# A change to a kernel

A Trainium2 kernel in Tile. Each change is traced through the code before it is run; then its result is given, and at the end why.

## The inputs

From the reference program:

~~~python
kernel_name = 'mk_adj_resnorm_d2_adj_128_e95858'
def setup_inputs(seed: int = 0):
    np.random.seed(seed)
    _w = jnp.asarray
    def _rec_inputs():
        import jax
        import jax.numpy as jnp
        _gk = jax.random.key(seed)
        x = -0.000929 + 1 * jax.random.normal(jax.random.fold_in(_gk, 1), (3327, 128), jnp.float32)
        _w = (1.0 + jnp.arange(3327, dtype=jnp.float32)) ** -0.5
        _w = _w / _w.mean()
        _pij = jnp.clip(0.00480914 * _w[:, None] * _w[None, :], 0.0, 1.0)
        _a = jax.random.uniform(jax.random.fold_in(_gk, 2), (3327, 3327)) < _pij
        _a = jnp.logical_or(_a, jnp.eye(3327, dtype=bool))
        _af = _a.astype(jnp.float32)
        adj = _af
        return x, adj
    x, adj = _rec_inputs()
    def _L0_gnn_setup():
        import jax, jax.numpy as jnp
        import numpy as np
        N = 8192
        D = 128
        EDGE_P = 0.005
        key = jax.random.key(seed)
        kx, ka, kb = jax.random.split(key, 3)
        x = jax.random.normal(kx, (N, D), dtype=jnp.float32)
        adj = (jax.random.uniform(ka, (N, N)) < EDGE_P).astype(jnp.float32)
        adj = jnp.maximum(adj, jnp.eye(N, dtype=jnp.float32))
        beta = jax.random.uniform(kb, (1,), dtype=jnp.float32)
        return {'x': x, 'adj': adj, 'beta': beta}
    _L0_gnn_all = _L0_gnn_setup()
    _L0_gnn_in = {k: v for k, v in _L0_gnn_all.items() if k in ('beta', )}
    del _L0_gnn_all
    def _L1_gnn_setup():
        import jax, jax.numpy as jnp
        import numpy as np
        N = 1024
        D = 128
        H = 8
        key = jax.random.key(seed)
        ks = jax.random.split(key, 7)
        s = (D * H) ** (-0.5)
        return {'x': jax.random.normal(ks[0], (N, D), dtype=jnp.float32), 'spatial_encoding': jax.random.normal(ks[1], (N, N), dtype=jnp.float32), 'edge_encoding': jax.random.normal(ks[2], (N, N), dtype=jnp.float32), 'Wq': jax.random.normal(ks[3], (D * H, D), dtype=jnp.float32) * s, 'Wk': jax.random.normal(ks[4], (D * H, D), dtype=jnp.float32) * s, 'Wv': jax.random.normal(ks[5], (D * H, D), dtype=jnp.float32) * s, 'Wo': jax.random.normal(ks[6], (D, D * H), dtype=jnp.float32) * s}
    _L1_gnn_all = _L1_gnn_setup()
    _L1_gnn_in = {k: v for k, v in _L1_gnn_all.items() if k in ('Wq', 'Wk', 'Wv', 'Wo', )}
    del _L1_gnn_all
    return {
        "x": x,
        "adj": adj,
        "L0_gnn_beta": _L0_gnn_in["beta"],
        "L1_gnn_Wq": _L1_gnn_in["Wq"],
        "L1_gnn_Wk": _L1_gnn_in["Wk"],
        "L1_gnn_Wv": _L1_gnn_in["Wv"],
        "L1_gnn_Wo": _L1_gnn_in["Wo"],
    }
~~~

## The kernel

This version passes the check below.

~~~python
import math
from contextlib import ExitStack
import concourse.bass as bass
import concourse.tile as tile
from concourse import mybir
from concourse.bass import ds
from concourse.masks import make_identity
from concourse._compat import with_exitstack
F32 = mybir.dt.float32
F32R = mybir.dt.float32r
BF16 = mybir.dt.bfloat16
AF = mybir.ActivationFunctionType
ALU = mybir.AluOpType
AX = mybir.AxisListType
PSUM = bass.MemoryType.PSUM
DRAM = bass.MemoryType.DRAM
P = 128
N = 3327
T = 26
NP = P * T
D = 128
H = 8
C = D * H
HG = P // H
NG = D // HG
QT = 3
NB = (T + QT - 1) // QT
G4 = D // 4
KR = 4 * H
W = 416
PC = 2 * W
NPC = NP // PC
PAD = -1.0e20
BIG = 3.0e38
EPS = 1e-5
FULL = ((0, 112), (112, P - 1))
@with_exitstack
def gnn_two_layers(
    ctx: ExitStack,
    tc: tile.TileContext,
    x: bass.AP,
    adj: bass.AP,
    beta: bass.AP,
    wqT: bass.AP,
    wkT: bass.AP,
    wvT: bass.AP,
    woT: bass.AP,
    out: bass.AP,
):
    nc = tc.nc
    const = ctx.enter_context(tc.tile_pool(name="const", bufs=1))
    dram = ctx.enter_context(tc.tile_pool(name="dram", bufs=1, space=DRAM))
    small = ctx.enter_context(tc.tile_pool(name="small", bufs=4))
    ident = const.tile([P, P], F32, name="ident")
    make_identity(nc, ident)
    two = const.tile([P, P], BF16, name="two")
    nc.vector.tensor_scalar_mul(two, ident, 2.0)
    real = const.tile([P, 1], F32, name="real")
    nc.vector.tensor_scalar(real, ident[:, P - 1 : P], -1.0, 1.0, op0=ALU.mult, op1=ALU.add)
    q_s = dram.tile([NP, C], F32, name="q_s")
    k_s = dram.tile([NP, C], F32, name="k_s")
    v_s = dram.tile([NP, C], F32, name="v_s")
    o_s = dram.tile([NP, C], F32, name="o_s")
    qp_s = dram.tile([D, H, 2, NP], F32, name="qp_s")
    kp_s = dram.tile([D, H, 2, NP], F32, name="kp_s")
    vt_s = dram.tile([G4, P, 4, T, H + 1], F32, name="vt_s")
    aT_s = dram.tile([T, P, T, P], BF16, name="aT_s")
    x1_s = dram.tile([T, P, D], F32, name="x1_s")
    def node_rows(a: bass.AP, t: int, width: int, parts: int = P, first: int = 0):
        return bass.AP(
            tensor=a.tensor,
            offset=a.offset + (first * T + t) * width,
            ap=[[T * width, parts], [1, width]],
        )
    def node_parts():
        return [(slice(a, b), T * D) for a, b in FULL] + [(slice(P - 1, P), (T - 1) * D)]
    def node_blocks(a: bass.AP, part: slice, width: int):
        return bass.AP(
            tensor=a.tensor,
            offset=a.offset + part.start * T * D,
            ap=[[T * D, part.stop - part.start], [1, width]],
        )
    def heads(a: bass.AP):
        return bass.AP(
            tensor=a.tensor,
            offset=a.offset,
            ap=[[HG * N * H, NG], [T * H, P], [N * H, HG], [1, T * H]],
        )
    def load_adj(pool, t: int):
        raw = pool.tile([P, NP], F32, name="raw")
        nc.gpsimd.memset(raw[:, N:NP], PAD)
        if t < T - 1:
            nc.sync.dma_start(raw[:, :N], node_rows(adj, t, N))
        else:
            for a, b in FULL:
                nc.sync.dma_start(raw[a:b, :N], node_rows(adj, t, N, b - a, a))
            nc.sync.dma_start(raw[P - 1 : P, :N], node_rows(adj, t - 1, N, 1, P - 1))
        return raw
    def every(a: bass.AP, t: int):
        return a.rearrange("r (p t) -> r t p", t=T)[:, t, :]
    def layernorm(dst: bass.AP, src: bass.AP):
        stats = small.tile([P, T, nc.vector.BN_STATS_DIM], F32, name="ln_stats", bufs=1)
        mv = small.tile([P, T, nc.vector.BN_AGGR_DIM], F32, name="ln_mv", bufs=1)
        rstd = small.tile([P, T], F32, name="ln_rstd", bufs=1)
        for t in range(T):
            nc.vector.bn_stats(stats[:, t, :], src[:, t, :])
            nc.vector.bn_aggr(mv[:, t, :], stats[:, t, :])
        nc.vector.tensor_scalar(rstd, mv[:, :, 1], EPS, None, op0=ALU.add)
        nc.scalar.activation(rstd, rstd, AF.Sqrt)
        nc.vector.reciprocal(rstd, rstd)
        for t in range(T):
            nc.vector.tensor_scalar(
                dst[:, t, :],
                src[:, t, :],
                mv[:, t, 0:1],
                rstd[:, t : t + 1],
                op0=ALU.subtract,
                op1=ALU.mult,
            )
    def copy(i: int, dst: bass.AP, src: bass.AP):
        if i % 2:
            nc.scalar.copy(dst, src)
        else:
            nc.vector.tensor_copy(dst, src)
    def piece(a: bass.AP, j: int):
        return a[:, j * PC : (j + 1) * PC].rearrange("p (a b) -> p a b", a=2)
    def turn(ps, block, c: int):
        n = min(4, T - 4 * c)
        tp = ps.tile([P, 4, P], F32, name="tp")
        for i in range(n):
            nc.tensor.transpose(tp[:, i, :], block(4 * c + i), ident)
        return tp[:, :n, :], 4 * c, 4 * c + n
    NCH = (T + 3) // 4
    with ExitStack() as l0:
        big = l0.enter_context(tc.tile_pool(name="l0_big", bufs=1))
        adj_raw = l0.enter_context(tc.tile_pool(name="adj_raw", bufs=3))
        work = l0.enter_context(tc.tile_pool(name="l0_work", bufs=2))
        one_n = l0.enter_context(tc.tile_pool(name="l0_n", bufs=1))
        ptp = l0.enter_context(tc.tile_pool(name="l0_pt", bufs=2))
        ps_sc = l0.enter_context(tc.tile_pool(name="l0_sc", bufs=2, space=PSUM))
        ps_tp = l0.enter_context(tc.tile_pool(name="l0_tp", bufs=2, space=PSUM))
        ps_x = l0.enter_context(tc.tile_pool(name="l0_x", bufs=1, space=PSUM))
        def score_piece(lhsT, rhs, j):
            sc = ps_sc.tile([P, 2, 512], F32, name="sc")
            for i in range(2):
                c = j * PC + i * W
                nc.tensor.matmul(sc[:, i, :W], lhsT, rhs[:, c : c + W], start=True, stop=True)
            return sc[:, :, :W]
        class Tile0:
            pass
        tiles = [Tile0() for _ in range(T)]
        half = NP // 2
        def load(t: int):
            u = tiles[t]
            u.raw = load_adj(adj_raw, t)
            u.xr = ptp.tile([P, D], F32, name="xr", bufs=5)
            if t < T - 1:
                nc.sync.dma_start(u.xr, node_rows(x, t, D))
            else:
                nc.gpsimd.memset(u.xr, 0.0)
                nc.sync.dma_start(u.xr[: P - 1], node_rows(x, t, D, P - 1))
        def adj_chunk(t: int, c: int):
            u = tiles[t]
            if c == 0:
                u.aT = ptp.tile([P, T, P], BF16, name="aT", bufs=1)
            tp, a, b = turn(ps_tp, lambda k: every(u.raw, k), c)
            nc.scalar.copy(u.aT[:, a:b, :], tp)
            if c == NCH - 1:
                nc.sync.dma_start(aT_s[t], u.aT)
        def mask(t: int):
            u = tiles[t]
            nc.scalar.activation(u.raw, u.raw, AF.Identity, bias=minus, scale=1.0e9)
        def inverse_log(t: int):
            u = tiles[t]
            u.y = work.tile([P, NP], F32, name="y")
            nc.scalar.activation(u.y, norm_k, AF.Ln, bias=norm_c[:, t : t + 1])
        def part_of(i: int):
            return slice(i * half, (i + 1) * half)
        def inverse_exp(t: int, i: int):
            y = tiles[t].y[:, part_of(i)]
            nc.scalar.activation(y, y, AF.Exp, scale=-1.0)
        def inverse_product(t: int, i: int):
            u = tiles[t]
            if i == 0:
                u.n = one_n.tile([P, NP], F32, name="n")
            h = part_of(i)
            nc.vector.scalar_tensor_tensor(
                u.n[:, h], norm_k[:, h], norm_c[:, t : t + 1], u.y[:, h], op0=ALU.add, op1=ALU.mult
            )
        def inverse_newton(t: int, i: int):
            u = tiles[t]
            y = u.y[:, part_of(i)]
            nc.vector.scalar_tensor_tensor(
                y, u.n[:, part_of(i)], -2.0, y, op0=ALU.add, op1=ALU.mult
            )
        def scores(t: int, j: int):
            u = tiles[t]
            if j == 0:
                u.s = work.tile([P, NP], F32, name="s")
                u.mn = small.tile([P, NPC], F32, name="mn")
            sc = score_piece(every(xT, t), xT, j)
            nc.vector.scalar_tensor_tensor(
                piece(u.s, j), sc, by_q[:, t : t + 1], piece(u.y, j), op0=ALU.mult, op1=ALU.mult
            )
            nc.vector.tensor_tensor_reduce(
                out=piece(u.s, j),
                in0=piece(u.s, j),
                in1=piece(u.raw, j),
                scale=-1.0,
                scalar=BIG if j == 0 else u.mn[:, j - 1 : j],
                op0=ALU.add,
                op1=ALU.min,
                accum_out=u.mn[:, j : j + 1],
            )
        def weights(t: int, i: int):
            u = tiles[t]
            if i == 0:
                u.den = small.tile([P, 2], F32, name="den0")
            part = u.s[:, part_of(i)]
            nc.scalar.activation(
                part, part, AF.Exp, bias=u.mn[:, NPC - 1 : NPC], scale=-1.0,
                accum_out=u.den[:, i : i + 1],
            )
        def turn_weights(t: int, c: int):
            u = tiles[t]
            if c == 0:
                u.pts = {}
            tp, a, b = turn(ps_tp, lambda k: u.s[:, k * P : (k + 1) * P], c)
            u.pts[c] = ptp.tile([P, 4, P], F32, name="pt")[:, : b - a, :], a, b
            if c in (3, 5):
                nc.scalar.copy(u.pts[c][0], tp)
            else:
                nc.vector.tensor_copy(u.pts[c][0], tp)
        def weigh0(t: int, c: int):
            u = tiles[t]
            if c == 0:
                u.acc = ps_x.tile([P, 512], F32, name="acc0")[:, :D]
            pt, a, b = u.pts.pop(c)
            for k in range(a, b):
                nc.tensor.matmul(
                    u.acc, pt[:, k - a, :], xn[:, k, :], start=(k == 0), stop=(k == T - 1)
                )
        def norm_begin(t: int):
            u = tiles[t]
            rden = small.tile([P, 1], F32, name="rden0")
            nc.vector.tensor_reduce(rden, u.den, axis=AX.X, op=ALU.add)
            nc.vector.reciprocal(rden, rden)
            u.hid = small.tile([P, D], F32, name="hid")
            nc.vector.scalar_tensor_tensor(u.hid, u.acc, rden, u.xr, op0=ALU.mult, op1=ALU.add)
            stats = small.tile([P, nc.vector.BN_STATS_DIM], F32, name="stats0")
            u.mv = small.tile([P, nc.vector.BN_AGGR_DIM], F32, name="mv0")
            nc.vector.bn_stats(stats, u.hid)
            nc.vector.bn_aggr(u.mv, stats)
            u.var = small.tile([P, 1], F32, name="var0")
            nc.vector.tensor_scalar(u.var, u.mv[:, 1:2], EPS, None, op0=ALU.add)
        def norm_root(t: int):
            u = tiles[t]
            u.r = small.tile([P, 1], F32, name="r0")
            nc.scalar.activation(u.r, u.var, AF.Ln)
            nc.scalar.activation(u.r, u.r, AF.Exp, scale=-0.5)
        def norm_end(t: int):
            u = tiles[t]
            w = small.tile([P, 1], F32, name="w0")
            nc.vector.tensor_mul(w, u.r, u.r)
            nc.vector.tensor_mul(w, w, u.var)
            nc.vector.tensor_scalar(w, w, -0.5, 1.5, op0=ALU.mult, op1=ALU.add)
            nc.vector.tensor_mul(u.r, u.r, w)
            u.x1 = ptp.tile([P, D], F32, name="x1")
            nc.vector.tensor_scalar(
                u.x1, u.hid, u.mv[:, 0:1], u.r, op0=ALU.subtract, op1=ALU.mult
            )
            nc.sync.dma_start(x1_s[t], u.x1)
        def project_turn(t: int):
            u = tiles[t]
            tp = ps_x.tile([P, 512], F32, name="pq")
            nc.tensor.transpose(tp[:, :P], u.x1, ident)
            u.x1T = ptp.tile([P, P], F32, name="x1T")
            nc.scalar.copy(u.x1T, tp[:, :P])
        def project(t: int, k: int):
            u = tiles[t]
            n, i = divmod(k, 2)
            if i == 0:
                u.row = ptp.tile([P, C], F32, name="row")
            cols = slice(i * 512, (i + 1) * 512)
            pq = ps_x.tile([P, 512], F32, name="pq")
            nc.tensor.matmul(pq, u.x1T, ws[n][:, cols], start=True, stop=True)
            nc.scalar.activation(
                u.row[:, cols], pq, AF.Copy, scale=float(D) ** -0.5 if n == 0 else 1.0
            )
            if i == 1:
                nc.sync.dma_start(node_rows((q_s, k_s, v_s)[n], t, C), u.row)
        with tc.manual_schedule(
            engines={
                mybir.EngineType.PE,
                mybir.EngineType.Activation,
                mybir.EngineType.DVE,
                mybir.EngineType.Pool,
            }
        ):
            xn = big.tile([P, T, D], F32, name="xn")
            nc.gpsimd.memset(xn[:, T - 1, :], 0.0)
            w = (T - 1) * P
            nc.sync.dma_start(xn[:, : T - 1, :], x[:w].rearrange("(t p) d -> p t d", p=P))
            nc.sync.dma_start(xn[: N - w, T - 1, :], x[w:])
            xs = work.tile([P, T, D], F32, name="s")
            nc.gpsimd.memset(xs[:, T - 1, :], 0.0)
            xf = xs.rearrange("p t d -> p (t d)")
            for part, width in node_parts():
                nc.sync.dma_start(xf[part, :width], node_blocks(x, part, width))
            nbeta = const.tile([P, 1], F32, name="nbeta")
            nc.sync.dma_start(
                nbeta, bass.AP(tensor=beta.tensor, offset=beta.offset, ap=[[0, P], [1, 1]])
            )
            ones = const.tile([P, P], F32, name="ones")
            nc.gpsimd.memset(ones, 1.0)
            minus = const.tile([P, 1], F32, name="minus")
            nc.gpsimd.memset(minus, -1.0e9)
            for t in range(3):
                load(t)
            ws = []
            for name, wT in (("wq", wqT), ("wk", wkT), ("wv", wvT)):
                wt = big.tile([P, C], F32, name=name)
                nc.sync.dma_start(wt, wT)
                ws.append(wt)
            nc.gpsimd.tensor_mul(xs, xs, xs)
            norm_q = const.tile([P, T], F32, name="norm_q")
            nc.vector.reduce_sum(norm_q, xs, axis=AX.X)
            nc.scalar.activation(norm_q, norm_q, AF.Sqrt)
            nc.vector.tensor_scalar_max(norm_q, norm_q, 1e-20)
            by_q = const.tile([P, T], F32, name="by_q")
            nc.vector.reciprocal(by_q, norm_q)
            norm_c = const.tile([P, T], F32, name="norm_c")
            nc.vector.tensor_scalar_mul(norm_c, by_q, 1e-7)
            nc.vector.tensor_scalar(by_q, by_q, nbeta, -1.0, op0=ALU.mult, op1=ALU.mult)
            xT = big.tile([P, NP], F32, name="xT")
            sqT = work.tile([P, NP], F32, name="s")
            for c in range(NCH):
                tp, a, b = turn(ps_tp, lambda t: xn[:, t, :], c)
                cols = slice(a * P, b * P)
                tp = tp.rearrange("p t k -> p (t k)")
                copy(c, xT[:, cols], tp)
                nc.gpsimd.tensor_mul(sqT[:, cols], xT[:, cols], xT[:, cols])
            norm_k = big.tile([P, NP], F32, name="norm_k")
            for j in range(NPC):
                nc.scalar.activation(piece(norm_k, j), score_piece(ones, sqT, j), AF.Sqrt)
            nc.scalar.preload_act_table_set("natural_log_exp_and_others")
            for t in range(-2, T + 3):
                def there(n: int):
                    return 0 <= n < T
                for k in range(8):
                    if k == 0 and there(t - 3):
                        project(t - 3, 5)
                    if k == 0 and there(t - 2):
                        norm_begin(t - 2)
                    if k == 0 and there(t - 1):
                        weights(t - 1, 0)
                        weights(t - 1, 1)
                    if k == 0 and there(t - 2):
                        norm_root(t - 2)
                    if there(t):
                        for i in {0: (0, 1), 2: (2,), 4: (3,)}.get(k, ()):
                            scores(t, i)
                    if k == 0 and there(t + 1):
                        inverse_log(t + 1)
                        inverse_exp(t + 1, 0)
                        inverse_exp(t + 1, 1)
                        mask(t + 1)
                    if k == 1 and there(t - 2):
                        norm_end(t - 2)
                    if k > 0 and there(t - 1):
                        turn_weights(t - 1, k - 1)
                        if k > 1:
                            weigh0(t - 1, k - 2)
                    if k == 3 and there(t - 2):
                        project_turn(t - 2)
                    if there(t + 1):
                        for step, i in {
                            3: ((inverse_product, 0),),
                            4: ((inverse_newton, 0),),
                            5: ((inverse_product, 1),),
                            6: ((inverse_newton, 1),),
                        }.get(k, ()):
                            step(t + 1, i)
                    if there(t + 2):
                        for i in {4: (0, 1), 5: (2, 3), 6: (4, 5), 7: (6,)}.get(k, ()):
                            adj_chunk(t + 2, i)
                    if k == 5 and there(t + 3) and t >= 0:
                        load(t + 3)
                    if k > 2 and there(t - 2):
                        project(t - 2, k - 3)
                if there(t - 1):
                    weigh0(t - 1, NCH - 1)
    with ExitStack() as at:
        keys = at.enter_context(tc.tile_pool(name="at_k", bufs=3))
        fix = at.enter_context(tc.tile_pool(name="at_fix", bufs=1))
        sm = at.enter_context(tc.tile_pool(name="at_sm", bufs=2))
        ps_m = at.enter_context(tc.tile_pool(name="at_m", bufs=1, space=PSUM))
        QB = QT * P
        AHEAD, LAG = 7, 2
        parts = []
        for i in range(2):
            three = sm.tile([P, QT, 4, 32], BF16, name=f"parts{i}", bufs=1)
            nc.vector.memset(three, 0.0)
            parts.append(three)
        aT = fix.tile([P, T, QB], BF16, name="aT1")
        eT = fix.tile([P, T, QB], F32, name="eT1")
        units = [(b, g) for b in range(NB) for g in range(G4)]
        NU = len(units)
        def width(b):
            return min(QT, T - b * QT) * P
        def load_adj_tile(b, j):
            w = width(b)
            nc.sync.dma_start(
                aT[:, j, :w].rearrange("p (q n) -> p q n", n=P),
                aT_s[b * QT : b * QT + w // P, :, j].rearrange("q p n -> p q n"),
            )
        def exp_adj_tile(b, j):
            w = width(b)
            nc.scalar.activation(eT[:, j, :w], aT[:, j, :w], AF.Exp, scale=2.0)
        class Unit:
            pass
        def load_unit(i):
            b, g = units[i]
            u = Unit()
            u.i, u.b, u.g = i, b, g
            u.nq = width(b)
            u.nt = u.nq // P
            u.kx = keys.tile([P, NP], F32R, name="kx")
            u.qx = keys.tile([P, QB], F32R, name="qx")
            kx, qx = u.kx.bitcast(F32), u.qx.bitcast(F32)
            for c in range(2):
                nc.sync.dma_start(
                    kx.rearrange("(y c) n -> c y n", c=2)[c],
                    kp_s[4 * g : 4 * g + 4].rearrange("d f r n -> (d f r) n"),
                )
                for r in range(2):
                    nc.sync.dma_start(
                        qx.rearrange("(y r c) n -> r c y n", r=2, c=2)[r, c, :, : u.nq],
                        qp_s[4 * g : 4 * g + 4, :, c, b * QB : b * QB + u.nq].rearrange(
                            "d f n -> (d f) n"
                        ),
                    )
            u.vt = keys.tile([P, 4, T, H + 1], F32, name="vt")
            nc.sync.dma_start(u.vt, vt_s[g])
            if g % 2 == 0:
                load_unit.mx = sm.tile([P, 2, 4, QT, 7], F32, name="mx")
            u.mx_both = load_unit.mx
            u.mx = u.mx_both[:, g % 2]
            u.cx = sm.tile([P, QB], BF16, name="cx")
            return u
        def rows(a):
            return slice(32 * a, 32 * a + KR)
        def max_steps(u, w):
            if width(units[u][0]) == 2 * P:
                full = [((q,), c) for q in range(2) for c in range(6)] + [((0, 1), 6)]
                pairs = [x for v in (u, w) for k in full for x in ((v, (2, 3), *k), None)]
                ones = [(v, (a,), *k) for v in (u, w) for k in full for a in range(2)]
                return list(zip(pairs, ones))
            full = [((q,), c) for q in range(3) for c in range(6)]
            left = ((0, 1), 6)
            def one(v, hs, ks):
                return [(v, (a,), *k) for k in ks for a in hs]
            lo, hi = (0, 1), (2, 3)
            pairs = [(u, lo, *k) for k in full[:12]] + [(u, lo, (2,), 6)]
            ones = one(u, hi, full[13:] + [left]) + one(u, lo, full[12:] + [left])
            pairs += [(u, hi, *k) for k in full[:13]] + [(u, hi, (2,), 6)]
            pairs += [(w, hi, *k) for k in full[:12]]
            ones += one(w, lo, full[13:] + [left])
            pairs += [(w, lo, *k) for k in full[:13]]
            ones += one(w, hi, full[12:] + [left])
            assert len(pairs) == len(ones) == 2 * T
            return list(zip(pairs, ones))
        def max_product(u, dst, a, q, c):
            k0, k1 = (c * 512, c * 512 + 512) if c < 6 else (3072, NP)
            nc.tensor.matmul(
                dst,
                u.qx[rows(a), q * P : (q + 1) * P],
                u.kx[rows(a), k0:k1],
                start=True,
                stop=True,
            )
        def max_pair(i, hs, qs, c):
            u = us[i]
            m = ps_m.tile([P, 2, 512], F32, name="m2")
            h = slice(hs[0], hs[1] + 1)
            if c < 6:
                for k, a in enumerate(hs):
                    max_product(u, m[:, k], a, qs[0], c)
                nc.vector.tensor_reduce(u.mx[:, h, qs[0], c], m, axis=AX.X, op=ALU.max)
                return
            if len(qs) == 2:
                parts_of, dst = [(u, q) for q in qs], u.mx[:, h, qs[0] : qs[1] + 1, c]
            else:
                both = (u, us[i + 1])
                parts_of = [(v, qs[0]) for v in both]
                dst = u.mx_both[:, :, h, qs[0], c].rearrange("p v h -> p h v")
            for x, (v, q) in enumerate(parts_of):
                for k, a in enumerate(hs):
                    max_product(v, m[:, k, x * 256 : (x + 1) * 256], a, q, c)
            nc.vector.tensor_reduce(
                dst, m.rearrange("p a (x k) -> p a x k", x=2), axis=AX.X, op=ALU.max
            )
        def max_single(i, hs, qs, c):
            u = us[i]
            m = ps_m.tile([P, 512], F32, name="m1")
            a = hs[0]
            if c < 6:
                max_product(u, m, a, qs[0], c)
                nc.vector.tensor_reduce(u.mx[:, a, qs[0], c : c + 1], m, axis=AX.X, op=ALU.max)
            else:
                for i, q in enumerate(qs):
                    max_product(u, m[:, i * 256 : (i + 1) * 256], a, q, c)
                nc.vector.tensor_reduce(
                    u.mx[:, a, qs[0] : qs[1] + 1, c],
                    m.rearrange("p (q k) -> p q k", q=2),
                    axis=AX.X,
                    op=ALU.max,
                )
        def shift_parts(u):
            neg = sm.tile([P, 4, QT], F32, name="neg")
            nc.vector.tensor_reduce(
                neg[:, :, : u.nt], u.mx[:, :, : u.nt], axis=AX.X, op=ALU.max, negate=True
            )
            neg = neg[:, :, : u.nt]
            t = parts[u.i % 2].rearrange("p q h x -> p h q x")[:, :, : u.nt]
            rest = sm.tile([P, 4, QT], F32, name="rest")
            rest = rest[:, :, : u.nt]
            nc.gpsimd.tensor_copy(t[:, :, :, 0], neg)
            nc.gpsimd.tensor_tensor(rest, neg, t[:, :, :, 0], ALU.subtract)
            nc.gpsimd.tensor_copy(t[:, :, :, 1], rest)
            nc.gpsimd.tensor_tensor(t[:, :, :, 2], rest, t[:, :, :, 1], ALU.subtract)
        def shift_turn(u, q, dst, start):
            for h in range(4):
                r = slice(32 * h, 32 * h + 32)
                nc.tensor.matmul(
                    dst[r],
                    parts[u.i % 2][:, q, h],
                    unit,
                    start=start,
                    stop=True,
                    tile_position=(0, 32 * h),
                    skip_group_check=True,
                )
        def add_adj(e, u, j):
            for c in range(4):
                r = slice(32 * c, 32 * c + 32)
                nc.tensor.matmul(
                    e[r, : u.nq],
                    two[:, r],
                    aT[:, j, : u.nq],
                    start=False,
                    stop=True,
                    tile_position=(0, 32 * c),
                    skip_group_check=True,
                )
        def shifts(u, es, hs):
            for e, a in zip(es, hs):
                r = slice(32 * a, 32 * a + 3)
                nc.tensor.matmul(
                    e[:, : u.nq], one[r], u.cx[r, : u.nq], start=True, stop=False, skip_group_check=True
                )
        def scores(u, j, es, hs, stop):
            for e, a in zip(es, hs):
                nc.tensor.matmul(
                    e[:, : u.nq],
                    u.kx[rows(a), j * P : (j + 1) * P],
                    u.qx[rows(a), : u.nq],
                    start=False,
                    stop=stop,
                    skip_group_check=True,
                )
        def weigh(u, j, pts):
            for h in range(4):
                nc.tensor.matmul(
                    acc[32 * h : 32 * h + H + 1, : u.nq],
                    u.vt[:, h, j],
                    pts[h // 2][:, h % 2, : u.nq],
                    start=(j == 0),
                    stop=(j == T - 1),
                    tile_position=(0, 32 * h),
                )
        def take(u):
            u.ot = sm.tile([P, QB], F32, name="ot")
            nc.scalar.copy(u.ot[:, : u.nq], acc[:, : u.nq])
        def values_turn(u, dst, start):
            for q in range(u.nt):
                for c in range(4):
                    k = q * P + 32 * c
                    nc.tensor.matmul(
                        dst[32 * c : 32 * c + 32, 36 * q : 36 * q + 36],
                        u.ot[:, k : k + 32],
                        nine.rearrange("p h r -> p (h r)"),
                        start=start,
                        stop=True,
                        tile_position=(0, 32 * c),
                        skip_group_check=True,
                    )
        def finish(u, src):
            of = sm.tile([P, QT, 4, H + 1], F32, name="of")
            nc.scalar.copy(of[:, : u.nt].rearrange("p q h r -> p (q h r)"), src[:, : 36 * u.nt])
            by = of.rearrange("p q h r -> p h q r")[:, :, : u.nt]
            ob = sm.tile([P, 4, QT, H], F32, name="ob")
            rec = sm.tile([P, 4, QT], F32, name="rec")
            nc.vector.reciprocal(rec[:, :, : u.nt], by[:, :, :, H])
            nc.gpsimd.tensor_tensor(
                ob[:, :, : u.nt],
                by[:, :, :, :H],
                rec[:, :, : u.nt].unsqueeze(3).to_broadcast([P, 4, u.nt, H]),
                ALU.mult,
            )
            dst = bass.AP(
                tensor=o_s.tensor,
                offset=o_s.offset + 4 * u.g * N * H + u.b * QT * H,
                ap=[[T * H, P], [N * H, 4], [1, u.nt * H]],
            )
            src = ob.rearrange("p h q f -> p h (q f)")
            if u.b < NB - 1:
                nc.sync.dma_start(dst, src)
            else:
                for a, b in FULL:
                    nc.sync.dma_start(dst[a:b], src[a:b, :, : u.nt * H])
                w = (u.nt - 1) * H
                nc.sync.dma_start(dst[P - 1 : P, :, :w], src[P - 1 : P, :, :w])
        with tc.manual_schedule(
            engines={
                mybir.EngineType.PE,
                mybir.EngineType.Activation,
                mybir.EngineType.DVE,
                mybir.EngineType.Pool,
            }
        ):
            us = {}
            steps = {}
            def max_step(k):
                i, j = divmod(k, 2 * T)
                if 2 * i >= NU:
                    return None
                if j == 0:
                    steps[i] = max_steps(2 * i, 2 * i + 1)
                return steps[i][j]
            def first_max(k):
                pair, single = max_step(k)
                max_pair(*pair)
                max_single(*single)
                if k == T:
                    shift_parts(us[0])
            with ExitStack() as pr:
                work = pr.enter_context(tc.tile_pool(name="pr_work", bufs=2))
                ps_tp = pr.enter_context(tc.tile_pool(name="pr_tp", bufs=4, space=PSUM))
                def prepare(g, src, dst):
                    nat = work.tile([P, HG, T * H], F32, name="nat")
                    nc.sync.dma_start(nat, heads(src)[g])
                    by_t = work.tile([P, T, P], F32, name="by_t", bufs=1)
                    nc.gpsimd.tensor_copy(
                        by_t.rearrange("p t (g h) -> p g t h", h=H),
                        nat.rearrange("p g (t h) -> p g t h", h=H),
                    )
                    for c in range(NCH):
                        tp, a, b = turn(ps_tp, lambda t: by_t[:, t], c)
                        tp = tp.rearrange("p t k -> p (t k)")
                        cols = slice(a * P, b * P)
                        n = (b - a) * P
                        high = work.tile([P, 512], F32R, name="high", bufs=4)[:, :n]
                        low = work.tile([P, 512], F32R, name="low", bufs=4)[:, :n]
                        nc.scalar.copy(high, tp)
                        nc.vector.tensor_sub(low, tp, high.bitcast(F32))
                        for i, part in enumerate((high, low)):
                            if b == T:
                                nc.vector.tensor_copy(
                                    part[:, n - 1 : n], part[:, n - 1 - P : n - P].bitcast(F32)
                                )
                            nc.sync.dma_start(
                                dst[g * HG : (g + 1) * HG, :, i, cols].rearrange(
                                    "d f n -> (d f) n"
                                ),
                                part.bitcast(F32),
                            )
                def prepare_values(g):
                    nat = work.tile([P, HG, T * H], F32, name="nat")
                    nc.sync.dma_start(nat, heads(v_s)[g])
                    for q in range(HG // 4):
                        vals = work.tile([P, 4, T, H + 1], F32, name="vals")
                        nc.gpsimd.memset(vals[:, :, :, H : H + 1], 1.0)
                        nc.gpsimd.tensor_copy(
                            vals[:, :, :, :H],
                            nat[:, 4 * q : 4 * q + 4].rearrange("p g (t h) -> p g t h", h=H),
                        )
                        nc.vector.tensor_scalar_mul(vals[:, :, T - 1], vals[:, :, T - 1], real)
                        nc.sync.dma_start(vt_s[4 * g + q], vals)
                k = 0
                for g in range(NG):
                    for src, dst in ((k_s, kp_s), (q_s, qp_s)):
                        prepare(g, src, dst)
                        for _ in range(3 if g > 1 else 0):
                            if k < T + AHEAD:
                                first_max(k)
                                k += 1
                    prepare_values(g)
                    if g == 0:
                        us[0], us[1] = load_unit(0), load_unit(1)
                        for j in range(T):
                            load_adj_tile(0, j)
                    if 0 < g < 5:
                        for j in range(7 * (g - 1), min(7 * g, T)):
                            exp_adj_tile(0, j)
                while k < T + AHEAD:
                    first_max(k)
                    k += 1
            pp = at.enter_context(tc.tile_pool(name="at_p", bufs=4))
            ps_a = at.enter_context(tc.tile_pool(name="at_a", bufs=2, space=PSUM))
            ps_b = at.enter_context(tc.tile_pool(name="at_b", bufs=1, space=PSUM))
            ps_o = at.enter_context(tc.tile_pool(name="at_o", bufs=1, space=PSUM))
            acc = ps_o.tile([P, 512], F32, name="acc")
            nc.vector.memset(acc, 0.0)
            one = fix.tile([P, P], BF16, name="one")
            nc.vector.tensor_copy(one, ones)
            unit = fix.tile([P, P], BF16, name="unit")
            nc.vector.tensor_copy(unit, ident)
            nine = fix.tile([P, 4, H + 1], F32, name="nine")
            nc.vector.tensor_copy(
                nine, ident.rearrange("p (h x) -> p h x", h=4)[:, :, : H + 1]
            )
            def new_a():
                return [ps_a.tile([P, 512], F32, name="ea") for _ in range(2)]
            e = ps_b.tile([P, 2, 512], F32, name="eb")
            for q in range(QT):
                shift_turn(us[0], q, e[:, 0, q * P : (q + 1) * P], True)
            nc.scalar.copy(us[0].cx, e[:, 0, :QB])
            todo = []
            turn = []
            done = None
            for s in range(NU * T + LAG):
                i, j = divmod(s, T)
                u = us.get(i)
                if u is not None:
                    if j == 2 and i + 2 < NU:
                        us[i + 2] = load_unit(i + 2)
                    k = s + T + AHEAD
                    pair, single = max_step(k) or (None, None)
                    early = pair is not None and pair[1] == (0, 1)
                    e_b = ps_b.tile([P, 2, 512], F32, name="eb")
                    b01 = [e_b[:, x] for x in range(2)]
                    shifts(u, b01, (2, 3))
                    if early:
                        max_pair(*pair)
                    elif single is not None:
                        max_single(*single)
                    scores(u, j, b01, (2, 3), True)
                    pt_b = pp.tile([P, 2, QB], F32, name="pb")
                    nc.scalar.activation(pt_b[:, :, : u.nq], e_b[:, :, : u.nq], AF.Exp)
                    nc.gpsimd.tensor_tensor(
                        pt_b[:, :, : u.nq],
                        pt_b[:, :, : u.nq],
                        eT[:, j, : u.nq].unsqueeze(1).to_broadcast([P, 2, u.nq]),
                        ALU.mult,
                    )
                    e_a = new_a()
                    if early:
                        max_single(*single)
                    elif pair is not None:
                        max_pair(*pair)
                    shifts(u, e_a, (0, 1))
                    scores(u, j, e_a, (0, 1), False)
                    free = e_a[0][:, QB:]
                    x = us.get(i + 1)
                    copies = []
                    q = j - (T - 4)
                    if x is not None and 0 <= q < x.nt:
                        shift_turn(x, q, free, False)
                        copies.append(
                            lambda: nc.scalar.copy(x.cx[:, q * P : (q + 1) * P], free)
                        )
                    if j == T - 6 and done is not None:
                        values_turn(done, free, False)
                        copies.append(lambda: finish(done, free))
                    pt_a = pp.tile([P, 2, QB], F32, name="pa")
                    for h, e in enumerate(e_a):
                        add_adj(e, u, j)
                    for h, e in enumerate(e_a):
                        nc.scalar.activation(pt_a[:, h, : u.nq], e[:, : u.nq], AF.Exp)
                    for f in copies:
                        f()
                    todo.append((u, j, (pt_a, pt_b)))
                    if k % (2 * T) in (T, 2 * T - 1):
                        v = us.get(k // (2 * T) * 2 + (k % (2 * T) > T))
                        if v is not None:
                            shift_parts(v)
                if s >= LAG:
                    w = todo.pop(0)
                    weigh(*w)
                    if w[1] == T - 1:
                        take(w[0])
                        done = us.pop(w[0].i)
                if turn and turn[0][0] <= s:
                    exp_adj_tile(*turn.pop(0)[1:])
                if u is not None and i + 1 < NU and units[i + 1][0] != u.b:
                    load_adj_tile(u.b + 1, j)
                    turn.append((s + 5, u.b + 1, j))
            e = ps_b.tile([P, 2, 512], F32, name="eb")
            values_turn(done, e[:, 0], True)
            finish(done, e[:, 0])
    with ExitStack() as fi:
        big = fi.enter_context(tc.tile_pool(name="fi_big", bufs=1))
        work = fi.enter_context(tc.tile_pool(name="fi_work", bufs=3))
        ps = fi.enter_context(tc.tile_pool(name="fi_ps", bufs=2, space=PSUM))
        ps_tp = fi.enter_context(tc.tile_pool(name="fi_tp", bufs=2, space=PSUM))
        wo = big.tile([P, H, D], F32, name="wo")
        nc.sync.dma_start(wo, woT.rearrange("(m p) c -> p m c", p=P))
        hid = big.tile([P, T, D], F32, name="hid1")
        for t in range(T):
            row = work.tile([P, C], F32, name="orow")
            if t < T - 1:
                nc.sync.dma_start(row, node_rows(o_s, t, C))
            else:
                for a, b in FULL:
                    nc.sync.dma_start(row[a:b], node_rows(o_s, t, C, b - a, a))
                nc.sync.dma_start(row[P - 1 : P], node_rows(o_s, t - 1, C, 1, P - 1))
            x1 = work.tile([P, D], F32, name="x1r")
            nc.sync.dma_start(x1, x1_s[t])
            oT = work.tile([P, H, P], F32, name="oT")
            for half_i in range(2):
                tp = ps_tp.tile([P, 4, P], F32, name="otp")
                for i in range(4):
                    m = 4 * half_i + i
                    nc.tensor.transpose(tp[:, i, :], row[:, m * P : (m + 1) * P], ident)
                copy(half_i, oT[:, 4 * half_i : 4 * half_i + 4, :], tp)
            pp = ps.tile([P, D], F32, name="pp")
            for m in range(H):
                nc.tensor.matmul(pp, oT[:, m, :], wo[:, m, :], start=(m == 0), stop=(m == H - 1))
            nc.vector.tensor_add(hid[:, t, :], pp, x1)
        res = big.tile([P, T, D], F32, name="res")
        layernorm(res, hid)
        rf = res.rearrange("p t d -> p (t d)")
        for part, width in node_parts():
            nc.sync.dma_start(node_blocks(out, part, width), rf[part, :width])
_OUT = ((N, D), "float32")
def kernel(x, adj, L0_gnn_beta, L1_gnn_Wq, L1_gnn_Wk, L1_gnn_Wv, L1_gnn_Wo):
    import numpy as np
    import concourse.bacc as bacc
    from concourse.bass_utils import run_bass_kernel_spmd
    given = {
        "x": x,
        "adj": adj,
        "beta": L0_gnn_beta,
        "wqT": np.asarray(L1_gnn_Wq).T,
        "wkT": np.asarray(L1_gnn_Wk).T,
        "wvT": np.asarray(L1_gnn_Wv).T,
        "woT": np.asarray(L1_gnn_Wo).T,
    }
    nc = bacc.Bacc("TRN2", target_bir_lowering=False, num_devices=1)
    arrays, args = {}, []
    for name, a in given.items():
        a = np.ascontiguousarray(a)
        arrays[f"in_{name}_dram"] = a
        args.append(
            nc.dram_tensor(
                f"in_{name}_dram", a.shape, mybir.dt.from_np(a.dtype), kind="ExternalInput"
            ).ap()
        )
    shape, dtype = _OUT
    args.append(
        nc.dram_tensor("out_0_dram", shape, mybir.dt.from_np(np.dtype(dtype)), kind="ExternalOutput").ap()
    )
    with tile.TileContext(nc) as tc:
        gnn_two_layers(tc, *args)
    r = run_bass_kernel_spmd(nc, [arrays], core_ids=[0])
    return r.results[0]["out_0_dram"]
~~~

## The check

Each version is built for the chip and then run in the instruction-level simulator with its race detector on. The run must end, and the outputs must be finite and agree with the reference within bounds. A version can fail by a data race, a semaphore race, a deadlock, NaN or inf, wrong values, a read of memory that it has not written, or a refusal by the build. The simulator fills memory that was never written with NaN and refuses most reads of bytes that still belong to an earlier tile. Tile gives a tile its slot at its first write; tiles of one tag take their slots in the order in which the code first writes them, while other ready work may be reordered; a deadlock over slots is found when the kernel is built. The race detector takes semaphore waits and drains, with what follows from them, as order. Queue order serves between TensorE's matmuls and transposes, except in the row-tile case below; on another engine it does not order a compute instruction's write after an earlier compute instruction's read, whatever the distance. It also counts as data races, when nothing orders them, two engines on one PSUM bank and 32-partition quadrant, reads included; two matmuls from different row tiles of one tiling mode into one bank and quadrant; and two Pool instructions in which different Q7 cores both read or both write the same 16 partitions, the cores being counted from each operand's start partition. A wait on an engine's compute instruction covers its earlier compute instructions. Most reads of SBUF or PSUM bytes last written under another tensor's name are refused, padding included.

## Change 1, to the kernel above

~~~diff
--- before.py
+++ after.py
@@ -55,6 +55,8 @@
     make_identity(nc, ident)
     two = const.tile([P, P], BF16, name="two")
     nc.vector.tensor_scalar_mul(two, ident, 2.0)
+    unit = const.tile([P, P], BF16, name="unit")
+    nc.vector.tensor_copy(unit, ident)
     real = const.tile([P, 1], F32, name="real")
     nc.vector.tensor_scalar(real, ident[:, P - 1 : P], -1.0, 1.0, op0=ALU.mult, op1=ALU.add)
     q_s = dram.tile([NP, C], F32, name="q_s")
@@ -86,16 +88,14 @@
             offset=a.offset,
             ap=[[HG * N * H, NG], [T * H, P], [N * H, HG], [1, T * H]],
         )
-    def load_adj(pool, t: int):
-        raw = pool.tile([P, NP], F32, name="raw")
+    def load_adj(raw, engine, t: int):
         nc.gpsimd.memset(raw[:, N:NP], PAD)
         if t < T - 1:
-            nc.sync.dma_start(raw[:, :N], node_rows(adj, t, N))
+            engine.dma_start(raw[:, :N], node_rows(adj, t, N))
         else:
             for a, b in FULL:
-                nc.sync.dma_start(raw[a:b, :N], node_rows(adj, t, N, b - a, a))
-            nc.sync.dma_start(raw[P - 1 : P, :N], node_rows(adj, t - 1, N, 1, P - 1))
-        return raw
+                engine.dma_start(raw[a:b, :N], node_rows(adj, t, N, b - a, a))
+            engine.dma_start(raw[P - 1 : P, :N], node_rows(adj, t - 1, N, 1, P - 1))
     def every(a: bass.AP, t: int):
         return a.rearrange("r (p t) -> r t p", t=T)[:, t, :]
     def layernorm(dst: bass.AP, src: bass.AP):
@@ -152,19 +152,27 @@
         half = NP // 2
         def load(t: int):
             u = tiles[t]
-            u.raw = load_adj(adj_raw, t)
+            u.raw = adj_raw.tile([P, NP], F32, name="raw")
+            load_adj(u.raw, nc.sync, t)
             u.xr = ptp.tile([P, D], F32, name="xr", bufs=5)
             if t < T - 1:
                 nc.sync.dma_start(u.xr, node_rows(x, t, D))
             else:
                 nc.gpsimd.memset(u.xr, 0.0)
                 nc.sync.dma_start(u.xr[: P - 1], node_rows(x, t, D, P - 1))
+        def load_bits(t: int):
+            u = tiles[t]
+            u.bits = adj_raw.tile([P, NP], BF16, name="bits", bufs=2)
+            load_adj(u.bits, nc.gpsimd, t)
         def adj_chunk(t: int, c: int):
             u = tiles[t]
             if c == 0:
                 u.aT = ptp.tile([P, T, P], BF16, name="aT", bufs=1)
-            tp, a, b = turn(ps_tp, lambda k: every(u.raw, k), c)
-            nc.scalar.copy(u.aT[:, a:b, :], tp)
+            a, b = 4 * c, min(4 * c + 4, T)
+            tp = ps_tp.tile([P, 4, P], F32, name="tp")
+            for k in range(a, b):
+                nc.tensor.matmul(tp[:, k - a], every(u.bits, k), unit, start=True, stop=True)
+            nc.scalar.copy(u.aT[:, a:b, :], tp[:, : b - a])
             if c == NCH - 1:
                 nc.sync.dma_start(aT_s[t], u.aT)
         def mask(t: int):
@@ -317,6 +325,8 @@
             nc.gpsimd.memset(minus, -1.0e9)
             for t in range(3):
                 load(t)
+            for t in range(2):
+                load_bits(t)
             ws = []
             for name, wT in (("wq", wqT), ("wk", wkT), ("wv", wvT)):
                 wt = big.tile([P, C], F32, name=name)
@@ -390,6 +400,8 @@
                         project(t - 2, k - 3)
                 if there(t - 1):
                     weigh0(t - 1, NCH - 1)
+                if there(t + 4) and t + 4 > 1:
+                    load_bits(t + 4)
     with ExitStack() as at:
         keys = at.enter_context(tc.tile_pool(name="at_k", bufs=3))
         fix = at.enter_context(tc.tile_pool(name="at_fix", bufs=1))
@@ -714,8 +726,6 @@
             nc.vector.memset(acc, 0.0)
             one = fix.tile([P, P], BF16, name="one")
             nc.vector.tensor_copy(one, ones)
-            unit = fix.tile([P, P], BF16, name="unit")
-            nc.vector.tensor_copy(unit, ident)
             nine = fix.tile([P, 4, H + 1], F32, name="nine")
             nc.vector.tensor_copy(
                 nine, ident.rearrange("p (h x) -> p h x", h=4)[:, :, : H + 1]
@@ -755,11 +765,11 @@
                         ALU.mult,
                     )
                     e_a = new_a()
+                    shifts(u, e_a, (0, 1))
                     if early:
                         max_single(*single)
                     elif pair is not None:
                         max_pair(*pair)
-                    shifts(u, e_a, (0, 1))
                     scores(u, j, e_a, (0, 1), False)
                     free = e_a[0][:, QB:]
                     x = us.get(i + 1)
~~~

### Trace

1. Hunks in order.
 - `unit` becomes a `const` tile, BF16 [128,128], written by VectorE from `ident`.
 - `load_adj` takes the destination and the DMA engine instead of allocating `raw`.
 - `load` allocates `raw` (tag `raw`, 3 slots). New `load_bits` allocates `bits`, BF16 [128,3328], `bufs=2` in `adj_raw`, loaded through `nc.gpsimd`.
 - `adj_chunk` replaces the `turn` of `raw` by matmuls of `bits` against `unit` into PSUM tag `tp`.
 - Prologue: `load_bits(0)` and `load_bits(1)`. Loop end: `load_bits(t + 4)`.
 - The later `unit` in pool `fix` goes away.
 - Attention loop: `shifts(u, e_a, (0, 1))` moves ahead of the max products.

2. `unit`. Readers are `adj_chunk` and `shift_turn`. Both find the name in the enclosing function, and the one assignment now stands before both. `nc.vector.tensor_copy(unit, ident)` follows `make_identity(nc, ident)`, and `const` stays open to the end, so no other tensor takes those bytes. Values 0 and 1 are exact in BF16. Closed.

3. Space in the first layer, bytes per partition, with small tiles rounded to 32:
 - const: 512+256+256+512 for the matrices, 3×32 and 3×128 for vectors and norms, 2016.
 - small: nine tags, 768×4 = 3072, plus layernorm 992, 4064.
 - l0_big: 3×13312 + 3×4096 = 52224.
 - adj_raw: 3×13312 = 39936, plus `bits` 2×6656 = 13312.
 - l0_work: 4×13312 = 53248; l0_n 13312.
 - l0_pt: 2560+6656+4096+1024+1024+8192 = 23552.
 
 The sum is 201664. The Trainium skill's SBUF page gives about 208 KiB usable, 212992 bytes, so about 11 KiB remains. In the attention part, 256 bytes only move from `fix` to `const`. Closed.

4. Is the new DMA legal? The source is F32 in DRAM, the destination BF16 in SBUF, and the issuer is `nc.gpsimd`. The Trainium skill's DMA page ties casting to the software generator on GpSimd, so this engine is the required one. `raw` stays F32 and goes through `nc.sync`, with no cast. Destination rows are contiguous runs of 3327 elements. For t=25 the pieces are partitions 0–111, 112–126 and 127. Closed.

5. Are all bytes of `bits` written? The memset covers column 3327 (bytes 6654–6655, 2-byte aligned) and the DMA covers columns 0–3326. At t=25 the three pieces join to all 128 partitions. `every(u.bits, k)` reads columns k, k+26, ..., k+3302; with k=25 the last is 3327. All of it is written under the name `bits`. The memset and the DMA share no byte. Closed.

6. Slots of `bits`.
 - Before the loop: 0 and 1 take the two slots.
 - t=-2: `adj_chunk(0, 0..6)` at k=4..7, then `load_bits(2)`.
 - t=-1: chunks of 1, then `load_bits(3)`.
 - t=10: chunks of 12, then `load_bits(14)`, whose slot was 12's.
 - t=21: chunks of 23, then `load_bits(25)`; t=22 passes `there(26)` as false.
 - t=23: chunks of 25.
 
 Each of 0..25 is loaded once and before its use, and the tile to be replaced is always the one just consumed. `t + 4 > 1` never cuts anything off, since t starts at -2.

7. Could Pool's fixed order make a cycle? The memset in `load_bits(t + 4)` waits for PE's chunks of t+2. Those need `bits(t+2)`, loaded two iterations before, and `tp` slots, which ACT and VectorE free. Do ACT or VectorE in iteration t wait for a later Pool instruction? Pool's loop work is only memsets and these DMAs: `load(t + 3)` at k=5 supplies `raw` to `mask(t+3)` in iteration t+2. Its own `raw` slot was tile t's, last read by `scores(t, 3)` at k=4. Every wait points backwards. In the prologue, `nc.gpsimd.tensor_mul(xs, xs, xs)` follows two DMA issues on free slots. No cycle.

8. Overwrite order for a reused `bits` slot: earlier PE reads against the new memset and the new DMA. Tile derives the release from all accessors of the old tile, and the writes to the slot wait on it. PE's reads themselves waited for the previous DMA, so the old write is ordered too. The DMA follows the memset on the Pool queue, which the Trainium skill's PSUM page calls a strict FIFO, and so comes behind the same wait. The matmuls have Tile dependences on both writers. Closed.

9. What does the matmul compute? `nc.tensor.matmul(tp[:, k - a], every(u.bits, k), unit, start=True, stop=True)` gives bits_k.T @ I, a transpose in an F32 PSUM tile. Both operands are BF16 from SBUF; the stationary step of 26 elements is within the fast-load range, and 128 output columns fit one bank. Each entry is one product with 1 plus 127 zeros. Could the pad give NaN? -1e20 is finite in BF16, and its products with 0 are zeros. The copy to BF16 `aT` gives the same rounded -1e20 as before. 0/1 entries are exact.

10. Four `start=True` matmuls go to one bank in turn. Each `start` clears written-bits, not data, and none of the slices accumulates later, so all four survive. All are full K=128, so there are no row tiles. `tp` and the tiles from `turn` share one tag of the same shape [128,4,128]. In the last chunk a=24 and b=26, so ACT reads `tp[:, :2]`, just the written part. Closed.

11. `raw` loses its PE reads. `mask` now waits for DMA and memset only, then rewrites `raw` in place on ACT. Does anything still need the unmasked values? `scores` wants the masked ones, and `adj_chunk` reads `bits`. Nothing is left over.

12. Moved `shifts`. `e_a` takes its `ea` slots there at the first write, as before. The wait is for the previous iteration's ACT reads: the two `pt_a` exponentials, and the `free` copies of `copies`, including the one in `finish`. Those depend on PE matmuls of the previous iteration, already queued. Can PE then starve DVE in a cycle? VectorE's reciprocal in `finish` needs ACT's copy, also earlier. No wait reaches the max products now behind `shifts`.

13. Do the interposed max products disturb the group? They write `m1` or `m2`; banks are 3 for those, 2 for `ea`, 2 for `eb`, 1 for `acc`, eight in all and disjoint. So no `start=True` of theirs clears bits of `ea`. Within one `ea` bank, `shifts` uses rows 32a..32a+2 and `scores` rows 32a..32a+31: the same row tile. `shifts` still precedes `scores`, `shift_turn`, `values_turn` and `add_adj`, so the `start=False` writes into `free` find cleared bits. `m1` and `m2` keep their own relative order behind VectorE reductions. Closed.

14. Weighing. No step left a fault. The riskiest new access is the casting Pool DMA into a reused `bits` slot; `load_bits(t + 4)` after the chunks of t+2, with Tile's release, closes it. What remains uncertain is how the build treats a software DMA inside the manual Pool order. The forecast is a pass.

Verdict before the run: it passes the check (chance of passing: 84 in 100).

### Result

The version passed the check. It also gave the right result on a Trainium2 chip.

## Why change 1 passed

A near version deadlocked:

~~~text
DeadlockException: Deadlock detected!
Tile tp_180 (needed by I-181, InstMatmult from kernel.py::131) is waiting for a slot of tag 'tp' (without tag= or offset=, a tile's tag is its name) of pool 'l0_tp' (bufs=2); all of that tag's slots are held by tp_166, tp_173.
Tile bits_143 (needed by I-144, InstMemset from kernel.py::92) is waiting for a slot of tag 'bits' (without tag= or offset=, a tile's tag is its name) of pool 'adj_raw' (bufs=2); all of that tag's slots are held by bits_127, bits_135.
[cut]
~~~

From that version to this one:

~~~diff
--- before.py
+++ after.py
@@ -155,6 +155,4 @@
             u.raw = adj_raw.tile([P, NP], F32, name="raw")
             load_adj(u.raw, nc.sync, t)
-            u.bits = adj_raw.tile([P, NP], BF16, name="bits", bufs=2)
-            load_adj(u.bits, nc.gpsimd, t)
             u.xr = ptp.tile([P, D], F32, name="xr", bufs=5)
             if t < T - 1:
@@ -163,4 +161,8 @@
                 nc.gpsimd.memset(u.xr, 0.0)
                 nc.sync.dma_start(u.xr[: P - 1], node_rows(x, t, D, P - 1))
+        def load_bits(t: int):
+            u = tiles[t]
+            u.bits = adj_raw.tile([P, NP], BF16, name="bits", bufs=2)
+            load_adj(u.bits, nc.gpsimd, t)
         def adj_chunk(t: int, c: int):
             u = tiles[t]
@@ -324,4 +326,6 @@
             for t in range(3):
                 load(t)
+            for t in range(2):
+                load_bits(t)
             ws = []
             for name, wT in (("wq", wqT), ("wk", wkT), ("wv", wvT)):
@@ -397,4 +401,6 @@
                 if there(t - 1):
                     weigh0(t - 1, NCH - 1)
+                if there(t + 4) and t + 4 > 1:
+                    load_bits(t + 4)
     with ExitStack() as at:
         keys = at.enter_context(tc.tile_pool(name="at_k", bufs=3))
~~~

The place most easily broken is Pool's program order in the prologue. `bits` has two slots, and a slot is freed only after PE runs `adj_chunk` on its tile. The prologue says `for t in range(2):` with `load_bits(t)`, so both memsets find free slots. `load_bits(t + 4)` stands at the end of the loop body; at t=-2 it loads tile 2 after PE's seven chunks of tile 0.

The near version loaded `bits` inside `load`, which `for t in range(3):` calls. The message names that third tile: `bits_143` waits in I-144, a memset, while `bits_127` and `bits_135` hold both slots.

The rest of the cycle is read from the code, under `tc.manual_schedule`. Pool's `nc.gpsimd.tensor_mul(xs, xs, xs)` stands behind that memset. VectorE's `reduce_sum` needs it, and ACT's first `Sqrt` needs that sum. The `copy` of the first `xT` chunk is on VectorE and of the second on ACT, behind those, so `tp_166` and `tp_173` (likely those two chunks) stay held. I-181 needs the third, `tp_180`, and PE never reaches `adj_chunk(0, 0)`, so `bits_127` is never released.

The rule, a slot waits for its tile's accessors, comes from the message and the Tile description.

The trace in hindsight. The forecast was right. Steps 6 and 7 decided it: step 6 places tile 2's load after tile 0's chunks, and step 7 sees that the prologue multiply follows loads "on free slots". Step 7 did not trace the consequence of a third load through VectorE, ACT and `tp`. The space sum of 201664 bytes, the slot trips and the eight banks recount correctly. Step 8's ordering rests partly on Tile's release, which no printed line shows. The open doubt in step 14, the software DMA inside the manual Pool order, is settled: the build accepted it, the simulator passed, and the chip gave the right result.

To carry over. When a prefetch into a tag with few slots is added to a manually ordered engine, count the loads issued before the first consumer. If they exceed the slots, check whether later work on that engine feeds the consumer's path.
